# A change to a kernel

A Trainium2 kernel in Tile. Each change is traced through the code before it is run; then its result is given, and at the end why.

## The inputs

From the reference program:

~~~python
kernel_name = 'mk_prb_d1_jaxref_r4_2f3741'
_drawn_inputs = setup_inputs
def setup_inputs(seed: int=0):
    np.random.seed(seed)
    _w = jnp.asarray
    def _L0_attn_setup():
        import jax, jax.numpy as jnp
        import numpy as np
        B, N, C, H = (8, 1024, 256, 16)
        D = C // H
        EPS = 1e-12
        def _l2norm(x):
            n = jnp.sqrt(jnp.sum(x * x, axis=-1, keepdims=True))
            return x / jnp.maximum(n, EPS)
        key = jax.random.key(seed)
        ks = jax.random.split(key, 5)
        return {'x': jax.random.normal(ks[0], (B, N, C), dtype=jnp.float32), 'qkv_w': jax.random.normal(ks[1], (C, 3 * C), dtype=jnp.float32) * 0.02, 'qkv_b': jax.random.normal(ks[2], (3 * C,), dtype=jnp.float32) * 0.02, 'proj_w': jax.random.normal(ks[3], (C, C), dtype=jnp.float32) * 0.02, 'proj_b': jax.random.normal(ks[4], (C,), dtype=jnp.float32) * 0.02}
    _L0_attn_in = _L0_attn_setup()
    def _L0_ffn_setup():
        import jax, jax.numpy as jnp
        import numpy as np
        HIDDEN = 256
        INTER = 1024
        key = jax.random.key(seed)
        k1, k2, k3, k4, k5 = jax.random.split(key, 5)
        hidden_states = jax.random.normal(k1, (4, 512, HIDDEN), dtype=jnp.float32)
        W1 = jax.random.normal(k2, (HIDDEN, INTER), dtype=jnp.float32) * (1.0 / np.sqrt(HIDDEN))
        b1 = jax.random.normal(k3, (INTER,), dtype=jnp.float32) * 0.02
        W2 = jax.random.normal(k4, (INTER, HIDDEN), dtype=jnp.float32) * (1.0 / np.sqrt(INTER))
        b2 = jax.random.normal(k5, (HIDDEN,), dtype=jnp.float32) * 0.02
        return {'hidden_states': hidden_states, 'W1': W1, 'b1': b1, 'W2': W2, 'b2': b2}
    _L0_ffn_in = _L0_ffn_setup()
    _d = {'L0_attn_x': _L0_attn_in['x'], 'L0_attn_qkv_w': _L0_attn_in['qkv_w'], 'L0_attn_qkv_b': _L0_attn_in['qkv_b'], 'L0_attn_proj_w': _L0_attn_in['proj_w'], 'L0_attn_proj_b': _L0_attn_in['proj_b'], 'L0_ffn_W1': _L0_ffn_in['W1'], 'L0_ffn_b1': _L0_ffn_in['b1'], 'L0_ffn_W2': _L0_ffn_in['W2'], 'L0_ffn_b2': _L0_ffn_in['b2']}
    _x0 = _d['L0_attn_x']
    _d['L0_attn_x'] = jax.random.normal(jax.random.fold_in(jax.random.key(seed), 1), (8, 1024, 256), dtype=_x0.dtype)
    del _x0
    return _d
def setup_inputs(seed=0):
    import zlib
    import numpy as np
    out = dict(_drawn_inputs(seed))
    spreads = {}
    factors = {'L0_attn_proj_b': 6.418, 'L0_ffn_b1': 8.0, 'L0_ffn_b2': 6.418}
    for name, (base, spread) in spreads.items():
        noise = np.random.default_rng([zlib.crc32(name.encode()), seed]).standard_normal(out[name].shape)
        drawn = base * np.exp(spread * noise) if base else spread * noise
        out[name] = jnp.asarray(drawn.astype(out[name].dtype))
    for name, factor in factors.items():
        out[name] = (out[name] * factor).astype(out[name].dtype)
    return out
~~~

## The kernel

This version passes the check below.

~~~python
from contextlib import ExitStack
import concourse.bass as bass
import concourse.tile as tile
from concourse import mybir
from concourse.bass import ts
from concourse.masks import make_identity
from concourse._compat import with_exitstack
F32 = mybir.dt.float32
AF = mybir.ActivationFunctionType
ALU = mybir.AluOpType
AX = mybir.AxisListType
@with_exitstack
def kernel_body(
    ctx: ExitStack,
    tc: tile.TileContext,
    x: bass.AP,
    qkv_w: bass.AP,
    qkv_b: bass.AP,
    proj_w: bass.AP,
    proj_b: bass.AP,
    w1: bass.AP,
    b1: bass.AP,
    w2: bass.AP,
    b2: bass.AP,
    out: bass.AP,
):
    nc = tc.nc
    P = 128
    B, N, C = x.shape
    H, D = 16, 16
    assert H * D == C
    INTER = w1.shape[1]
    NT = N // P
    HT = NT // 2
    HN = N // 2
    KC = C // P
    FC = INTER // P
    G = P // D
    S = 32
    R = P // S
    NP, HP = NT // 2, HT // 2
    WARM = 15
    LN_EPS = 1e-5
    L2_EPS = 1e-12
    const = ctx.enter_context(tc.tile_pool(name="const", bufs=1))
    big = ctx.enter_context(tc.tile_pool(name="big", bufs=2))
    one = ctx.enter_context(tc.tile_pool(name="one", bufs=1))
    work = ctx.enter_context(tc.tile_pool(name="work", bufs=2))
    small = ctx.enter_context(tc.tile_pool(name="small", bufs=2))
    psum = ctx.enter_context(tc.tile_pool(name="psum", bufs=7, space=bass.MemoryType.PSUM))
    ps_mix = ctx.enter_context(tc.tile_pool(name="ps_mix", bufs=1, space=bass.MemoryType.PSUM))
    CJ = C // R
    def rows_v(v, b, n):
        return v[b].rearrange("(n p t) c -> n p t c", n=2, p=P)[n]
    def squares_v(v, b, n, j):
        return v[b].rearrange("(n s r t) (j c) -> n j s r t c", n=2, s=S, r=R, j=R)[n, j]
    def bank(shape, name):
        return psum.tile(shape, F32, tag="bank", name=name)
    xs, xqs, xns, xnTs, xSs, hTs, qks, qTs, mixes, Ms, hSs = ({} for _ in range(11))
    def load(b, cuts=(0, HT, NT)):
        if b not in xs:
            xs[b] = xns[b] = one.tile([P, NT, C], F32, tag=f"x{b % 2}", name=f"x_{b}")
        for i, j in zip(cuts, cuts[1:]):
            n = i // HT
            nc.sync.dma_start(
                out=xs[b][:, i:j, :],
                in_=rows_v(x, min(b, B - 1), n)[:, i - n * HT : j - n * HT, :],
            )
    def load_squares(b, halves=(0, 1)):
        xqs[b] = one.tile([P, 2, R, HT, CJ], F32, tag="xq", name=f"xq_{b}")
        for n in halves:
            for j in range(R):
                nc.sync.dma_start(out=xqs[b][ts(j, S), n], in_=squares_v(x, b, n, j))
    ctx.enter_context(tc.manual_schedule())
    wqkv_sb = const.tile([P, KC, 3 * C], F32, tag="wqkv", name="wqkv_sb")
    qkvb_sb = const.tile([P, 3 * C], F32, tag="qkvb", name="qkvb_sb")
    def load_wqkv(cols, queue=nc.sync):
        for k in range(KC):
            queue.dma_start(out=wqkv_sb[:, k, cols], in_=qkv_w[ts(k, P), cols])
    def load_qkvb(cols):
        nc.sync.dma_start(out=qkvb_sb[:, cols], in_=qkv_b[cols].partition_broadcast(P))
    of_qk, of_v = slice(0, 2 * C), slice(2 * C, 3 * C)
    load(0, (0, 1, 2, 4))
    load_qkvb(of_qk)
    load(0, (4, 6, 8))
    b1_rows = one.tile([FC, P], F32, tag="gT", name="b1_rows")
    nc.sync.dma_start(out=b1_rows, in_=b1.rearrange("(k p) -> k p", p=P))
    w1_sb = const.tile([P, KC, INTER], F32, tag="w1", name="w1_sb")
    for k in range(KC):
        nc.sync.dma_start(out=w1_sb[:, k, :], in_=w1[ts(k, P), :])
    load_wqkv(of_v)
    load_qkvb(of_v)
    projw_sb = const.tile([P, KC, C], F32, tag="projw", name="projw_sb")
    w2_sb = const.tile([P, FC, C], F32, tag="w2", name="w2_sb")
    ob = const.tile([P, 3, 2], F32, tag="ob", name="ob")
    def load_halves(dst, w):
        src = w.rearrange("(k p) (j m c) -> m j p k c", p=P, m=2, c=S)
        for m in range(2):
            for j in range(R):
                nc.sync.dma_start(out=dst[:, :, (m * R + j) * S : (m * R + j + 1) * S], in_=src[m, j])
    def load_rest():
        load_halves(projw_sb, proj_w)
        load_halves(w2_sb, w2)
        for i, v in enumerate((proj_b, b2)):
            for j in range(R):
                nc.sync.dma_start(
                    out=ob[ts(j, S), i, :],
                    in_=v.rearrange("(j m c) -> j c m", m=2, c=S)[j],
                )
    mean = one.tile([P, P], F32, tag="Mt", name="mean")
    nc.vector.memset(mean, 1.0 / P)
    ident = const.tile([P, P], F32, tag="ident", name="ident")
    make_identity(nc, ident)
    eps_sb = const.tile([P, 1], F32, tag="eps", name="eps_sb")
    nc.vector.memset(eps_sb, LN_EPS)
    root = const.tile([P, 1], F32, tag="root", name="root")
    nc.scalar.activation(root, eps_sb, AF.Sqrt)
    load_wqkv(of_qk, nc.scalar)
    ones = const.tile([P, 1], F32, tag="ones", name="ones")
    nc.vector.memset(ones, 1.0)
    blk = const.tile([P, G], F32, tag="blk", name="blk")
    nc.vector.tensor_reduce(blk, ident.rearrange("p (g d) -> p g d", d=D), AX.X, ALU.add)
    def sums_of_b(eng, blocks, t):
        b11, b12, b21, b22 = blocks
        for dst, p, q in (
            (t[0], b12, b11), (t[1], b22, t[0]), (b12, b22, b12), (t[2], b21, t[1]),
        ):
            eng.tensor_tensor(dst, p, q, ALU.subtract)
    def sums_of_a(eng, blocks, s1, s2, s4, s3=True):
        a11, a12, a21, a22 = blocks
        eng.tensor_tensor(s1, a21, a22, ALU.add)
        eng.tensor_tensor(s2, s1, a11, ALU.subtract)
        eng.tensor_tensor(s4, a12, s2, ALU.subtract)
        if s3:
            eng.tensor_tensor(a21, a11, a21, ALU.subtract)
    HM, FH, HC = INTER // 2, FC // 2, C // 2
    w1t = const.tile([P, 3, HM], F32, tag="w1t", name="w1t")
    w2t = const.tile([P, 3, FH, HC], F32, tag="w2t", name="w2t")
    def sums_of_w1():
        sums_of_b(
            nc.gpsimd, [w1_sb[:, k, ts(m, HM)] for k in range(2) for m in range(2)],
            [w1t[:, i, :] for i in range(3)],
        )
    def sums_of_w2():
        sums_of_b(
            nc.gpsimd, [w2_sb[:, ts(k, FH), ts(m, HC)] for k in range(2) for m in range(2)],
            [w2t[:, i, :, :] for i in range(3)],
        )
        nc.gpsimd.tensor_tensor(ob[:, 2, :], ob[:, 0, :], ob[:, 1, :], ALU.add)
    def halves(tt):
        return [tt[:, k, ts(n, HP), :, :] for n in range(2) for k in range(2)]
    def sums_of_x(b, part):
        a11, a12, a21, a22 = halves(xnTs[b])
        if part == 0:
            xSs[b] = [
                one.tile([P, HP, P, 2], F32, tag=f"xS{i}", name=f"xS{i}_{b}") for i in (1, 2)
            ]
            s1, s2 = xSs[b]
            nc.gpsimd.tensor_tensor(s1, a21, a22, ALU.add)
            nc.gpsimd.tensor_tensor(s2, s1, a11, ALU.subtract)
            if b > 0:
                s3_of_x(b)
        else:
            s4 = one.tile([P, HP, P, 2], F32, tag="xS4", name=f"xS4_{b}")
            nc.gpsimd.tensor_tensor(s4, a12, xSs[b][1], ALU.subtract)
            xSs[b].append(s4)
    def s3_of_x(b):
        a11, a12, a21, a22 = halves(xnTs[b])
        nc.gpsimd.tensor_tensor(a21, a11, a21, ALU.subtract)
    stats = {}
    def norm_stats(b, tiles):
        for _ in norm_stats_steps(b, tiles):
            pass
    def norm_stats_steps(b, tiles):
        xt, n = xs[b], len(tiles)
        st = work.tile([P, NT, 6], F32, tag="st", name=f"st_{b}_{tiles[0]}")[:, :n, :]
        mv = small.tile([P, NT, 2], F32, tag="mv", name=f"mv_{b}_{tiles[0]}")[:, :n, :]
        for i, t in enumerate(tiles):
            nc.vector.bn_stats(st[:, i, :], xt[:, t, :])
            yield
        for i in range(n):
            nc.vector.bn_aggr(mv[:, i, :], st[:, i, :])
        rstd = small.tile([P, NT], F32, tag="rstd", name=f"rstd_{b}_{tiles[0]}")[:, :n]
        nc.scalar.activation(rstd, mv[:, :, 1], AF.Sqrt, bias=eps_sb)
        for i, t in enumerate(tiles):
            stats[b, t] = i, mv, rstd
        yield
    def norm_scale(b, tiles, on_act):
        i, mv, rstd = stats[b, tiles[0]]
        nc.vector.reciprocal(rstd, rstd)
        if on_act:
            nmr = small.tile([P, NT], F32, tag="nmr", name=f"nmr_{b}_{i}")[:, : len(tiles)]
            nc.vector.scalar_tensor_tensor(nmr, mv[:, :, 0], -1.0, rstd, ALU.mult, ALU.mult)
            for t in tiles:
                stats[b, t] += (nmr,)
    def norm_apply(b, tiles):
        for t in tiles:
            xt, xn = xs[b][:, t, :], xns[b][:, t, :]
            i, mv, rstd, *nmr = stats.pop((b, t))
            if nmr:
                nc.scalar.activation(
                    xn, xt, AF.Identity, bias=nmr[0][:, i : i + 1], scale=rstd[:, i : i + 1]
                )
            else:
                nc.vector.tensor_scalar(
                    xn, xt, mv[:, i, 0:1], rstd[:, i : i + 1], ALU.subtract, ALU.mult
                )
    def turn_on_pe(dst, src, name, halves=(0, 1), copies=(nc.scalar.copy, nc.scalar.copy)):
        for h in halves:
            for kc in range(KC):
                tp = bank([P, HT, P], f"tp{name}_{h}_{kc}")
                for i in range(HT):
                    nc.tensor.transpose(tp[:, i, :], src[:, h * HT + i, ts(kc, P)], ident)
                copies[kc](
                    dst[:, kc, ts(h, HP), :, :].rearrange("p u m w -> p u w m"),
                    tp.rearrange("p (u w) m -> p u w m", w=2),
                )
    def turn(dst, src, name):
        sq = one.tile([P, R, KC, NP, S, 2], F32, tag="turn", name=f"turn_{name}")
        src = src[:, :, 0:C].rearrange("p (u w) (k j s) -> p j k u w s", w=2, k=KC, s=S)
        for j in range(R):
            nc.vector.transpose(sq[:, j, :, :, :, :].rearrange("p k u s w -> p k u w s"), src[:, j])
            for r in range(R):
                nc.sync.dma_start(
                    out=dst[ts(j, S), :, :, ts(r, S), :], in_=sq[ts(r, S), j, :, :, :, :]
                )
            yield
    turns = {}
    def turn_x(b):
        if b not in xnTs:
            xnTs[b] = big.tile([P, KC, NP, P, 2], F32, tag="xnT", name=f"xnT_{b}")
            turns["x", b] = turn(xnTs[b], xns[b], f"x_{b}")
        next(turns["x", b])
    def project(b, within={}, behind={}, held_to=0):
        xnT = xnTs[b]
        if b not in qks:
            qks[b] = one.tile([P, NT, 2 * C], F32, tag="qk", name=f"qk_{b}")
        qk = qks[b]
        late, held = [], []
        for h in range(2):
            ss = small.tile([P, HT, 2 * H], F32, tag="ssk" if h else "ssq", name=f"ss_{b}_{h}", bufs=1)
            for s in range(2):
                norms_of[b, h, s] = ss[:, :, ts(s, H)]
            for i in range(HT):
                t = h * HT + i
                pq = bank([P, 512], f"pq_{b}_{t}")
                for kc in range(KC):
                    nc.tensor.matmul(
                        pq, xnT[:, kc, t // 2, :, t % 2], wqkv_sb[:, kc, 0 : 2 * C],
                        start=(kc == 0), stop=(kc == KC - 1), skip_group_check=True,
                    )
                    if kc == 0:
                        within.get(t, lambda: None)()
                nc.vector.tensor_tensor(qk[:, t, :], pq, qkvb_sb[:, 0 : 2 * C], ALU.add)
                def square(t=t, ss=ss, i=i):
                    sq = work.tile([P, 2 * C], F32, tag="yt", name=f"sq_{b}_{t}")
                    nc.scalar.activation(sq, qk[:, t, :], AF.Square)
                    return lambda: nc.vector.tensor_reduce(
                        ss[:, i, :], sq.rearrange("p (g d) -> p g d", d=D), AX.X, ALU.add
                    )
                held.append(square)
                while held and t >= held_to:
                    late.append(held.pop(0)())
                    while len(late) > 1:
                        late.pop(0)()
                behind.get(t, lambda: None)()
        while late:
            late.pop(0)()
    norms_of = {}
    def invert(ss):
        nc.vector.tensor_scalar_max(ss, ss, L2_EPS * L2_EPS)
        nc.scalar.activation(ss, ss, AF.Sqrt)
        nc.vector.reciprocal(ss, ss)
    def norms_of_first(s):
        parts = [norms_of[0, h, s] for h in range(2)]
        for p in parts:
            nc.vector.tensor_scalar_max(p, p, L2_EPS * L2_EPS)
        yield
        for p in parts:
            nc.scalar.activation(p, p, AF.Sqrt)
        yield
        for p in parts:
            nc.vector.reciprocal(p, p)
        yield
    wt = const.tile([P, 3, C], F32, tag="wt", name="wt")
    dbias = const.tile([P, C], F32, tag="dbias", name="dbias")
    def sums_of_wqk():
        nc.gpsimd.tensor_tensor(dbias, qkvb_sb[:, 0:C], qkvb_sb[:, C : 2 * C], ALU.subtract)
        sums_of_b(
            nc.gpsimd, [wqkv_sb[:, k, ts(m, C)] for k in range(2) for m in range(2)],
            [wt[:, i, :] for i in range(3)],
        )
    def part_of_qk(b, n, g, m):
        return qks[b][:, n * HT + 2 * g : n * HT + 2 * g + 2, ts(m, C)]
    def squares_of(b, n, g, m, ss):
        sq = work.tile([P, 2, C], F32, tag="yt", name=f"sq_{b}_{n}_{g}_{m}")
        nc.scalar.activation(sq, part_of_qk(b, n, g, m), AF.Square)
        return lambda: nc.vector.tensor_reduce(
            ss[:, n * HT + 2 * g : n * HT + 2 * g + 2, :],
            sq.rearrange("p w (g d) -> p w g d", d=D), AX.X, ALU.add,
        )
    def project_by_sums(b):
        xnT, xS = xnTs[b], xSs[b]
        qks[b] = one.tile([P, NT, 2 * C], F32, tag="qk", name=f"qk_{b}")
        ss = small.tile([P, NT, H], F32, tag="ssk", name=f"ssk_{b}", bufs=1)
        a11, a12, s3, a22 = halves(xnT)
        s1, s2, s4 = xS
        b11, t3, b21, b22 = (wqkv_sb[:, k, ts(m, C)] for k in range(2) for m in range(2))
        t1, t2, t4 = (wt[:, i, :] for i in range(3))
        bq, bk = (
            qkvb_sb[:, ts(m, C)].unsqueeze(1).to_broadcast([P, 2, C]) for m in range(2)
        )
        def mm(dst, a, rhs, g, start, stop):
            for w in range(2):
                nc.tensor.matmul(
                    dst[:, w, :], a[:, g, :, w], rhs, start=start and w == 0, stop=stop,
                    skip_group_check=True,
                )
        def add(dst, p, q):
            nc.vector.tensor_tensor(dst, p, q, ALU.add)
            return dst
        def tmp(name, g):
            pool = work if name == "u2" else one
            return pool.tile([P, 2, C], F32, tag=name, name=f"{name}_q_{b}_{g}")
        banks = []
        for g, order in enumerate(("cade", "aedc")):
            banks.append({s: bank([P, 2, C], f"pq{s}_{b}_{g}") for s in order})
        u2s, late = [], []
        for g in range(2):
            a, c_, d, e = (banks[g][s] for s in "acde")
            mm(a, a11, b11, g, True, False)
            u1 = add(tmp("u1", g), a, bk)
            mm(e, s1, t1, g, True, False)
            mm(c_, s2, t2, g, True, True)
            u2 = add(tmp("u2", g), c_, u1)
            u2s.append(u2)
            mm(d, s3, t3, g, True, False)
            u3 = add(tmp("u3", g), d, u2)
            add(part_of_qk(b, 1, g, 1), e, u3)
            while late:
                late.pop(0)()
            late.append(squares_of(b, 1, g, 1, ss))
        for g in range(2):
            a, c_, d, e = (banks[g][s] for s in "acde")
            mm(a, a12, b21, g, False, True)
            add(part_of_qk(b, 0, g, 0), a, bq)
            mm(d, a22, t4, g, False, True)
            add(part_of_qk(b, 1, g, 0), d, u2s[g])
            mm(e, s4, b22, g, False, True)
            add(part_of_qk(b, 0, g, 1), e, u2s[g])
            while late:
                late.pop(0)()
            late.append(squares_of(b, 0, g, 1, ss))
        late.pop(0)()
        q1 = qks[b][:, HT:NT, 0:C]
        nc.gpsimd.tensor_tensor(
            q1, q1, dbias.unsqueeze(1).to_broadcast([P, HT, C]), ALU.add
        )
        invert(ss)
        for h in range(2):
            norms_of[b, h, 1] = ss[:, ts(h, HT), :]
            scale(nc.gpsimd, b, h, 1)
    def norms_of_q(b):
        ss = small.tile([P, NT, H], F32, tag="ssq", name=f"ssq_{b}", bufs=1)
        late = []
        for n in range(2):
            for g in range(2):
                late.append(squares_of(b, n, g, 0, ss))
                if len(late) == 2:
                    late.pop(0)()
        late.pop(0)()
        invert(ss)
        for h in range(2):
            norms_of[b, h, 0] = ss[:, ts(h, HT), :]
    def scale(eng, b, h, s):
        part = qks[b][:, ts(h, HT), ts(s, C)].rearrange("p t (g d) -> p t g d", d=D)
        eng.tensor_tensor(
            part, part,
            norms_of[b, h, s].unsqueeze(3).to_broadcast([P, HT, H, D]), ALU.mult,
        )
    def scale_q(b, h):
        scale(nc.vector, b, h, 0)
    def turn_q(b):
        if b not in qTs:
            qTs[b] = one.tile([P, KC, NP, P, 2], F32, tag="qT", name=f"qT_{b}")
            turns["q", b] = turn(qTs[b], qks[b], f"q_{b}")
        next(turns["q", b])
    def fold_bias_of_v():
        wv = wqkv_sb[:, :, of_v]
        of_rows = bank([P, C], "of_rows")
        nc.tensor.matmul(of_rows, mean, wv[:, 0, :], start=True, stop=True)
        yield
        a = one.tile([P, C], F32, tag="ksum", name="a")
        nc.vector.scalar_tensor_tensor(
            a, qkvb_sb[:, of_v], 1.0 / P, of_rows, ALU.mult, ALU.subtract
        )
        yield
        nc.vector.tensor_tensor(wv, wv, a.unsqueeze(1).to_broadcast([P, KC, C]), ALU.add)
        yield
    def shift(b):
        part = xns[b][:, :, 0:P]
        nc.scalar.activation(part, part, AF.Identity, bias=ones)
    def mix_g(b):
        qk, xn = qks[b], xns[b]
        gp = ps_mix.tile([P, KC, C], F32, tag="mix", name=f"gp_{b}")
        for f in range(KC):
            for t in range(NT):
                nc.tensor.matmul(
                    gp[:, f, :], xn[:, t, ts(f, P)], qk[:, t, C : 2 * C],
                    start=(t == 0), stop=(t == NT - 1),
                )
        gT = one.tile([P, KC, C], F32, tag="gT", name=f"gT_{b}")
        nc.scalar.copy(gT, gp)
        mixes[b] = gT
    gsums = {}
    def blocks_of_xn(b):
        return [xns[b][:, ts(n, HT), ts(f, P)] for f in range(KC) for n in range(2)]
    def blocks_of_kn(b):
        return [
            qks[b][:, ts(n, HT), C + f * P : C + (f + 1) * P] for n in range(2) for f in range(KC)
        ]
    def g_sums(b, part):
        a11, a12, a21, a22 = blocks_of_xn(b)
        b11, b12, b21, b22 = blocks_of_kn(b) if part else [None] * 4
        def tile_of(tag, name):
            return one.tile([P, HT, P], F32, tag=tag, name=f"g{name}_{b}")
        def sub(dst, p, q, op=ALU.subtract):
            nc.gpsimd.tensor_tensor(dst, p, q, op)
        if part == 0:
            s2 = tile_of("gs2", "s2")
            sub(a21, a11, a21)
            sub(s2, a22, a21)
            gsums[b] = [s2]
        elif part == 1:
            gs = one.tile([P, 4, HT, P], F32, tag="turn", name=f"gs_{b}")
            s1, s4, t1, t2 = (gs[:, i] for i in range(4))
            sub(t1, b12, b11)
            sub(s1, gsums[b][0], a11, ALU.add)
            sub(t2, b22, t1)
            sub(b12, b22, b12)
            gsums[b] += [s1, s4, t1, t2]
        else:
            s2, s1, s4, t1, t2 = gsums[b]
            t4 = tile_of("u1", "t4")
            sub(t4, b21, t2)
            sub(s4, a12, s2)
            gsums[b] = [s1, s2, s4, t1, t2, t4]
    def mix_g_by_sums(b):
        a11, a12, s3, a22 = blocks_of_xn(b)
        b11, t3, b21, b22 = blocks_of_kn(b)
        s1, s2, s4, t1, t2, t4 = gsums.pop(b)
        a = ps_mix.tile([P, P], F32, tag="mix", name=f"gpa_{b}")
        c_, d, e = (bank([P, P], f"gp{s}_{b}") for s in "cde")
        us = one.tile([P, 3, P], F32, tag="u3", name=f"u_g_{b}")
        def mm(dst, l, r, start, stop):
            for t in range(HT):
                nc.tensor.matmul(
                    dst, l[:, t, :], r[:, t, :], start=start and t == 0,
                    stop=stop and t == HT - 1, skip_group_check=True,
                )
        def add(dst, p, q):
            nc.vector.tensor_tensor(dst, p, q, ALU.add)
        mm(a, a11, b11, True, False)
        nc.scalar.copy(us[:, 0], a)
        mm(e, s1, t1, True, False)
        mm(c_, s2, t2, True, True)
        add(us[:, 1], c_, us[:, 0])
        mm(d, s3, t3, True, False)
        add(us[:, 2], d, us[:, 1])
        gT = one.tile([P, KC, C], F32, tag="gT", name=f"gT_{b}")
        add(gT[:, 1, P:C], e, us[:, 2])
        mm(a, a12, b21, False, True)
        nc.scalar.copy(gT[:, 0, 0:P], a)
        mm(d, a22, t4, False, True)
        add(gT[:, 1, 0:P], d, us[:, 1])
        mm(e, s4, b22, False, True)
        add(gT[:, 0, P:C], e, us[:, 1])
        mixes[b] = gT
    def mix_kv(b):
        gT = mixes.pop(b)
        kvp = ps_mix.tile([P, KC, P], F32, tag="mix", name=f"kvp_{b}")
        for c in range(KC):
            cols = slice(2 * C + c * P, 2 * C + (c + 1) * P)
            for f in range(KC):
                nc.tensor.matmul(
                    kvp[:, c, :], wqkv_sb[:, f, cols], gT[:, f, ts(c, P)],
                    start=(f == 0), stop=(f == KC - 1),
                )
        kvm = one.tile([P, KC, P], F32, tag="Mt", name=f"kvm_{b}")
        for c in range(KC):
            nc.vector.tensor_tensor(
                kvm[:, c, :].rearrange("p (g d) -> p g d", d=D),
                kvp[:, c, :].rearrange("p (g d) -> p g d", d=D),
                blk.unsqueeze(2).to_broadcast([P, G, D]), ALU.mult,
            )
        mixes[b] = kvm
    def mix_m(b):
        kvm = mixes.pop(b)
        mp = ps_mix.tile([P, KC, C], F32, tag="mix", name=f"mp_{b}")
        for c in range(KC):
            nc.tensor.matmul(mp[:, c, :], kvm[:, c, :], projw_sb[:, c, :], start=True, stop=True)
        M = one.tile([P, KC, C], F32, tag="M", name=f"M_{b}")
        Mt = one.tile([P, 3, HC], F32, tag="Mt", name=f"Mt_{b}")
        Ms[b] = M, Mt
        nc.vector.tensor_copy(M, mp)
        sums_of_b(
            nc.gpsimd, [M[:, k, ts(m, HC)] for k in range(2) for m in range(2)],
            [Mt[:, i, :] for i in range(3)],
        )
    def hidden(b):
        xnT, xS = xnTs[b], xSs[b]
        hT = one.tile([P, FC, NP, P, 2], F32, tag="hT", name=f"hT_{b}")
        hTs[b] = hT
        a11, a12, s3, a22 = halves(xnT)
        s1, s2, s4 = xS
        hSs[b] = hS = one.tile([P, 3, FH + 1, HP, P, 2], F32, tag="hS", name=f"hS_{b}")
        def mm(dst, lhsT, rhs, start, stop):
            nc.tensor.matmul(dst, lhsT, rhs, start=start, stop=stop, skip_group_check=True)
        def block(i, n, m):
            return hT[:, i + m * FH, ts(n, HP), :, :]
        def relu(i, n, m, src):
            fc = i + m * FH
            nc.scalar.activation(
                block(i, n, m), src, AF.Relu, bias=b1_sb[:, fc : fc + 1]
            )
        def add(dst, p, q):
            nc.vector.tensor_tensor(dst, p, q, ALU.add)
            return dst
        def tmp(name):
            pool = work if name[:2] == "u2" else one
            return pool.tile([P, HP, P, 2], F32, tag=name[:2], name=f"{name}_{b}")
        held = {}
        def first(i):
            a, c_, d = (bank([P, HP, P, 2], f"ph{s}_{b}_{i}") for s in "acd")
            lo = ts(i, P)
            mm(a, w1_sb[:, 0, lo], a11, True, False)
            u1 = tmp(f"u1_{i}")
            nc.scalar.copy(u1, a)
            mm(c_, w1t[:, 1, lo], s2, True, True)
            u2 = add(tmp(f"u2_{i}"), c_, u1)
            mm(d, w1_sb[:, 0, HM + i * P : HM + (i + 1) * P], s3, True, False)
            u3 = add(tmp(f"u3_{i}"), d, u2)
            held[i] = [a, d, u2, u3]
        def fifth(i):
            e = bank([P, HP, P, 2], f"phe_{b}_{i}")
            mm(e, w1t[:, 0, ts(i, P)], s1, True, False)
            relu(i, 1, 1, add(block(i, 1, 1), e, held[i].pop()))
            held[i].append(e)
        def last(i):
            a, d, u2, e = held.pop(i)
            lo = ts(i, P)
            mm(a, w1_sb[:, 1, lo], a12, False, True)
            relu(i, 0, 0, a)
            mm(d, w1t[:, 2, lo], a22, False, True)
            relu(i, 1, 0, add(block(i, 1, 0), d, u2))
            mm(e, w1_sb[:, 1, HM + i * P : HM + (i + 1) * P], s4, False, True)
            relu(i, 0, 1, add(block(i, 0, 1), e, u2))
        def sums_of_h(i):
            sums_of_a(
                nc.vector if b == B - 1 and i == FH - 1 else nc.gpsimd,
                [block(i, n, k) for n in range(2) for k in range(2)],
                *(hS[:, s, i] for s in range(3)),
            )
        by_sums = b < B - 1
        small_steps = first_steps(b) if b == 0 else later_steps(b)
        steps = [lambda: first(0), lambda: fifth(0)]
        for i in range(FH):
            if i + 1 < FH:
                steps += [lambda i=i: first(i + 1)]
            steps += [lambda i=i: last(i)]
            if i + 1 < FH:
                steps += [lambda i=i: fifth(i + 1)]
        of_h = {3: (0,), 6: (1,), 9: () if by_sums else (2,), 11: (2, 3) if by_sums else (3,)}
        for n, step in enumerate(steps):
            step()
            if by_sums and n == 10:
                sums_of_x(b + 1, 0)
            if by_sums and n == 11:
                sums_of_x(b + 1, 1)
            for i in of_h.get(n, ()):
                sums_of_h(i)
            for small in small_steps.get(n, ()):
                small()
    def first_steps(b):
        lo, hi, fold = range(HT), range(HT, NT), fold_bias_of_v()
        of_k, of_q = norms_of_first(1), norms_of_first(0)
        return {
            0: [lambda: load_squares(b), lambda: norm_apply(b + 1, lo)],
            1: [lambda: next(of_k)] * 3 + [lambda h=h: scale(nc.gpsimd, b, h, 1) for h in range(2)],
            2: [lambda: shift(b)],
            4: [
                lambda: norm_stats(b + 1, hi), lambda: norm_scale(b + 1, hi, True),
                lambda: norm_apply(b + 1, hi), lambda: next(of_q), lambda: next(of_q),
                lambda: next(of_q), lambda: mix_g(b), lambda: next(fold),
            ] + [lambda: turn_x(b + 1)] * R,
            5: [sums_of_w2, lambda: next(fold), lambda: next(fold)],
            6: [lambda: shift(b + 1), lambda: scale_q(b, 0)],
            7: [lambda: mix_kv(b)],
            8: [lambda: g_sums(b + 1, 0), lambda: scale_q(b, 1)],
            10: [lambda: mix_m(b)],
            11: [lambda: load(b + 2)],
        }
    def later_steps(b):
        return {
            0: [lambda: g_sums(b + 1, 0)] if b + 1 < B else [],
            1: [lambda: mix_kv(b)],
            2: [lambda: scale_q(b, 0)],
            3: [lambda: scale_q(b, 1)],
            4: [lambda: mix_m(b)],
            5: [lambda: turn_q(b)],
            6: [lambda: turn_q(b)],
            7: [lambda: turn_q(b)],
            8: [lambda: turn_q(b)],
            11: [lambda: sums_of_q(b)],
        }
    def sums_of_q(b):
        sums_of_a(
            nc.vector if b == B - 1 else nc.gpsimd,
            halves(qTs[b]), *(hSs[b][:, s, FH] for s in range(3)),
        )
    def product(dst, lhs, rhs, start, stop):
        for n, (l, r) in enumerate(zip(lhs, rhs)):
            nc.tensor.matmul(
                dst, l, r, start=start and n == 0, stop=stop and n == len(lhs) - 1,
                skip_group_check=True,
            )
    def second(b, early=lambda: None, between=lambda: None):
        xq, hT, hS, qT, (M, Mt) = xqs[b], hTs[b], hSs[b], qTs[b], Ms[b]
        a11, a12, s3, a22 = (
            [hT[:, i + k * FH, ts(n, HP), :, :] for i in range(FH)] + [qT[:, k, ts(n, HP), :, :]]
            for n in range(2) for k in range(2)
        )
        s1, s2, s4 = ([hS[:, s, i] for i in range(FH + 1)] for s in range(3))
        b11, t3, b21, b22 = (
            [w2_sb[:, i + k * FH, ts(m, HC)] for i in range(FH)] + [M[:, k, ts(m, HC)]]
            for k in range(2) for m in range(2)
        )
        t1, t2, t4 = ([w2t[:, s, i, :] for i in range(FH)] + [Mt[:, s, :]] for s in range(3))
        def tmp(name):
            pool = work if name in ("u2", "yt") else one
            return pool.tile([P, HP, P, 2], F32, tag=name, name=f"{name}_o_{b}")
        def add(dst, p, q):
            nc.vector.tensor_tensor(dst, p, q, ALU.add)
            return dst
        def turn_back(n, m, y):
            yt = tmp("yt").rearrange("p a b c -> p (a b c)").rearrange(
                "p (u w r c) -> p u w r c", w=2, r=R, c=S
            )
            nc.vector.transpose(
                yt.rearrange("p u w r c -> p u r w c"),
                y.rearrange("p u (s r) w -> p u r w s", r=R),
            )
            xh = xq[:, n, :, :, ts(m, S)].rearrange("p r t c -> p t r c")
            nc.gpsimd.tensor_tensor(xh, xh, yt.rearrange("p u w r c -> p (u w) r c"), ALU.add)
        def join(n, m, bank_, u):
            y = tmp("y")
            nc.vector.scalar_tensor_tensor(y, bank_, ob[:, 2, m : m + 1], u, ALU.add, ALU.add)
            turn_back(n, m, y)
        def store(n):
            for j in range(R):
                nc.sync.dma_start(out=squares_v(out, b, n, j), in_=xq[ts(j, S), n])
        def back_on_pe(m, y, tiles, name):
            tp = bank([P, HT, R, S], f"tp{name}_{b}")
            for t in tiles:
                nc.tensor.transpose(
                    tp[:, t].rearrange("p j c -> p (j c)"), y[:, t // 2, :, t % 2], ident
                )
            xh = xs[B].rearrange("p (n t) (j m c) -> n m p t j c", n=2, m=2, c=S)[1, m]
            at = slice(tiles[0], tiles[-1] + 1)
            nc.vector.tensor_tensor(xh[:, at], xh[:, at], tp[:, at], ALU.add)
        a, c_, d, e = (bank([P, HP, P, 2], f"po{s}_{b}") for s in "acde")
        if b < B - 1:
            parts = [lambda r: r]
        else:
            parts = [lambda r: r[:, 0], lambda r: r[:, 1, :, 0], lambda r: r[:, 1, :, 1]]
        ds = [parts[0](d)] + [
            part(bank([P, HP, P, 2], f"po{s}_{b}")) for s, part in zip("fg", parts[1:])
        ]
        product(a, b11, a11, True, False)
        u1 = tmp("u1")
        nc.scalar.copy(u1, a)
        product(c_, t2, s2, True, True)
        u2 = add(tmp("u2"), c_, u1)
        early()
        u3 = tmp("u3")
        for du, part in zip(ds, parts):
            product(du, t3, [part(r) for r in s3], True, False)
            add(part(u3), du, part(u2))
        between()
        product(e, t1, s1, True, False)
        if b < B - 1:
            join(1, 1, e, u3)
        else:
            y22 = tmp("u1")
            nc.vector.scalar_tensor_tensor(y22, e, ob[:, 2, 1:2], u3, ALU.add, ALU.add)
        yield
        product(a, b21, a12, False, True)
        y = tmp("y")
        nc.scalar.activation(y, a, AF.Identity, bias=ob[:, 2, 0:1])
        turn_back(0, 0, y)
        product(e, b22, s4, False, True)
        join(0, 1, e, u2)
        store(0)
        if b < B - 1:
            product(d, t4, a22, False, True)
            join(1, 0, d, u2)
            store(1)
        else:
            back_on_pe(1, y22, range(HT), "o22")
            y21 = tmp("y")
            def last_store(t, n):
                nc.scalar.dma_start(
                    out=rows_v(out, b, 1)[:, t : t + n, :], in_=xs[B][:, HT + t : HT + t + n, :]
                )
            for k in range(len(ds) + 1):
                if k < len(ds):
                    part = parts[k]
                    product(ds[k], t4, [part(r) for r in a22], False, True)
                    nc.vector.scalar_tensor_tensor(
                        part(y21), ds[k], ob[:, 2, 0:1], part(u2), ALU.add, ALU.add
                    )
                if k == 1:
                    back_on_pe(0, y21, (0, 1), "o21_0")
                    last_store(0, 2)
                elif k > 1:
                    back_on_pe(0, y21, (k,), f"o21_{k}")
                    last_store(k, 1)
        yield
    warm = bank([P, HT, P], "warm")
    nc.tensor.matmul(warm[:, 0, :], mean, mean, start=True, stop=True)
    def keep_warm(n):
        for i in range(n):
            nc.tensor.transpose(warm[:, i % HT, :], ident, ident)
    keep_warm(WARM)
    xnTs[0] = big.tile([P, KC, NP, P, 2], F32, tag="xnT", name="xnT_0")
    def turn_tile(t):
        tp = bank([P, KC, P], f"tpx_{t}")
        for kc in range(KC):
            nc.tensor.transpose(tp[:, kc, :], xns[0][:, t, ts(kc, P)], ident)
        nc.scalar.copy(xnTs[0][:, :, t // 2, :, t % 2], tp)
    def scale_and_apply(t):
        norm_scale(0, (t,), False)
        norm_apply(0, (t,))
    norm_stats(0, (0,))
    scale_and_apply(0)
    turn_tile(0)
    keep_warm(3)
    norm_stats(0, (1,))
    norm_stats(0, (2,))
    scale_and_apply(1)
    norm_stats(0, (3,))
    scale_and_apply(2)
    scale_and_apply(3)
    sums_of_w1()
    b1_sb = const.tile([P, FC], F32, tag="b1", name="b1_sb")
    def tiles_2_3():
        for t in (2, 3):
            turn_tile(t)
        norm_stats(0, (4, 5))
        norm_stats(0, (6, 7))
        norm_scale(0, (4, 5), True)
        norm_scale(0, (6, 7), True)
        norm_apply(0, (4, 5))
        norm_apply(0, (6, 7))
    def tiles_4_to_7():
        for t in range(HT, NT):
            turn_tile(t)
        b1_ps = bank([P, FC], "b1_ps")
        nc.tensor.transpose(b1_ps, b1_rows, ident[:FC, :FC])
        nc.vector.tensor_copy(b1_sb, b1_ps)
        sums_of_x(0, 0)
        sums_of_x(0, 1)
    load(1)
    of_next = norm_stats_steps(1, range(HT))
    project(
        0, {0: lambda: turn_tile(1), 1: tiles_2_3, 3: tiles_4_to_7},
        {t: lambda n=n: [next(of_next) for _ in range(n)] for t, n in ((4, 1), (5, 1), (6, 1), (7, 2))},
        3,
    )
    norm_scale(1, range(HT), True)
    s3_of_x(0)
    sums_of_wqk()
    load_rest()
    for b in range(B):
        if b > 0:
            load_squares(b, (0,) if b == B - 1 else (0, 1))
            if b + 2 < B:
                load(b + 2)
            if b == B - 1:
                load(B, (HT, NT))
        hidden(b)
        if b == 0:
            qTs[0] = one.tile([P, KC, NP, P, 2], F32, tag="qT", name="qT_0")
            turn_on_pe(qTs[0], qks[0], "q_0")
            sums_of_q(0)
        if b + 1 < B:
            project_by_sums(b + 1)
            g_sums(b + 1, 1)
            def early():
                if b + 2 < B:
                    norm_stats(b + 2, range(NT))
                    norm_scale(b + 2, range(NT), True)
            def between():
                g_sums(b + 1, 2)
                norms_of_q(b + 1)
            out_parts = second(b, early, between)
        else:
            out_parts = second(b)
        next(out_parts)
        if b + 1 < B:
            mix_g_by_sums(b + 1)
        if b + 2 < B:
            norm_apply(b + 2, range(NT))
            for _ in range(R):
                turn_x(b + 2)
        next(out_parts)
        if b + 2 < B:
            shift(b + 2)
_INS = [
    "L0_attn_x", "L0_attn_qkv_w", "L0_attn_qkv_b", "L0_attn_proj_w", "L0_attn_proj_b",
    "L0_ffn_W1", "L0_ffn_b1", "L0_ffn_W2", "L0_ffn_b2",
]
_OUTS = [((8, 1024, 256), "float32")]
def kernel(**inputs):
    import numpy as _np
    import concourse.bacc as _bacc
    import concourse.tile as _tile
    from concourse import mybir as _mybir
    from concourse.bass_utils import run_bass_kernel_spmd as _run
    nc = _bacc.Bacc("TRN2", target_bir_lowering=False, num_devices=1)
    arrays, args = {}, []
    for name in _INS:
        a = _np.ascontiguousarray(inputs[name])
        arrays[f"in_{name}_dram"] = a
        args.append(nc.dram_tensor(f"in_{name}_dram", a.shape, _mybir.dt.from_np(a.dtype), kind="ExternalInput").ap())
    for i, (shape, dtype) in enumerate(_OUTS):
        dt = _mybir.dt.from_np(_np.dtype(dtype))
        args.append(nc.dram_tensor(f"out_{i}_dram", shape, dt, kind="ExternalOutput").ap())
    with _tile.TileContext(nc) as tc:
        kernel_body(tc, *args)
    r = _run(nc, [arrays], core_ids=[0])
    got = tuple(r.results[0][f"out_{i}_dram"] for i in range(len(_OUTS)))
    return got[0]
~~~

## The check

Each version is built for the chip and then run in the instruction-level simulator with its race detector on. The run must end, and the outputs must be finite and agree with the reference within bounds. A version can fail by a data race, a semaphore race, a deadlock, NaN or inf, wrong values, a read of memory that it has not written, or a refusal by the build. The simulator fills memory that was never written with NaN and refuses most reads of bytes that still belong to an earlier tile. Tile gives a tile its slot at its first write; tiles of one tag take their slots in the order in which the code first writes them, while other ready work may be reordered; a deadlock over slots is found when the kernel is built.

## Change 1, to the kernel above

~~~diff
--- before.py
+++ after.py
@@ -99,8 +99,8 @@
             for j in range(R):
                 nc.sync.dma_start(out=dst[:, :, (m * R + j) * S : (m * R + j + 1) * S], in_=src[m, j])
     def load_rest():
+        load_halves(w2_sb, w2)
         load_halves(projw_sb, proj_w)
-        load_halves(w2_sb, w2)
         for i, v in enumerate((proj_b, b2)):
             for j in range(R):
                 nc.sync.dma_start(
@@ -146,6 +146,7 @@
             nc.gpsimd, [w2_sb[:, ts(k, FH), ts(m, HC)] for k in range(2) for m in range(2)],
             [w2t[:, i, :, :] for i in range(3)],
         )
+    def sum_of_biases():
         nc.gpsimd.tensor_tensor(ob[:, 2, :], ob[:, 0, :], ob[:, 1, :], ALU.add)
     def halves(tt):
         return [tt[:, k, ts(n, HP), :, :] for n in range(2) for k in range(2)]
@@ -205,16 +206,6 @@
                 nc.vector.tensor_scalar(
                     xn, xt, mv[:, i, 0:1], rstd[:, i : i + 1], ALU.subtract, ALU.mult
                 )
-    def turn_on_pe(dst, src, name, halves=(0, 1), copies=(nc.scalar.copy, nc.scalar.copy)):
-        for h in halves:
-            for kc in range(KC):
-                tp = bank([P, HT, P], f"tp{name}_{h}_{kc}")
-                for i in range(HT):
-                    nc.tensor.transpose(tp[:, i, :], src[:, h * HT + i, ts(kc, P)], ident)
-                copies[kc](
-                    dst[:, kc, ts(h, HP), :, :].rearrange("p u m w -> p u w m"),
-                    tp.rearrange("p (u w) m -> p u w m", w=2),
-                )
     def turn(dst, src, name):
         sq = one.tile([P, R, KC, NP, S, 2], F32, tag="turn", name=f"turn_{name}")
         src = src[:, :, 0:C].rearrange("p (u w) (k j s) -> p j k u w s", w=2, k=KC, s=S)
@@ -236,7 +227,7 @@
         if b not in qks:
             qks[b] = one.tile([P, NT, 2 * C], F32, tag="qk", name=f"qk_{b}")
         qk = qks[b]
-        late, held = [], []
+        late, held, adds = [], [], []
         for h in range(2):
             ss = small.tile([P, HT, 2 * H], F32, tag="ssk" if h else "ssq", name=f"ss_{b}_{h}", bufs=1)
             for s in range(2):
@@ -251,7 +242,13 @@
                     )
                     if kc == 0:
                         within.get(t, lambda: None)()
-                nc.vector.tensor_tensor(qk[:, t, :], pq, qkvb_sb[:, 0 : 2 * C], ALU.add)
+                adds.append(
+                    lambda t=t, pq=pq: nc.vector.tensor_tensor(
+                        qk[:, t, :], pq, qkvb_sb[:, 0 : 2 * C], ALU.add
+                    )
+                )
+                while adds and t > 0:
+                    adds.pop(0)()
                 def square(t=t, ss=ss, i=i):
                     sq = work.tile([P, 2 * C], F32, tag="yt", name=f"sq_{b}_{t}")
                     nc.scalar.activation(sq, qk[:, t, :], AF.Square)
@@ -299,7 +296,7 @@
             ss[:, n * HT + 2 * g : n * HT + 2 * g + 2, :],
             sq.rearrange("p w (g d) -> p w g d", d=D), AX.X, ALU.add,
         )
-    def project_by_sums(b):
+    def project_by_sums(b, within=()):
         xnT, xS = xnTs[b], xSs[b]
         qks[b] = one.tile([P, NT, 2 * C], F32, tag="qk", name=f"qk_{b}")
         ss = small.tile([P, NT, H], F32, tag="ssk", name=f"ssk_{b}", bufs=1)
@@ -330,6 +327,8 @@
             a, c_, d, e = (banks[g][s] for s in "acde")
             mm(a, a11, b11, g, True, False)
             u1 = add(tmp("u1", g), a, bk)
+            for step in within[g : g + 1]:
+                step()
             mm(e, s1, t1, g, True, False)
             mm(c_, s2, t2, g, True, True)
             u2 = add(tmp("u2", g), c_, u1)
@@ -378,8 +377,6 @@
             part, part,
             norms_of[b, h, s].unsqueeze(3).to_broadcast([P, HT, H, D]), ALU.mult,
         )
-    def scale_q(b, h):
-        scale(nc.vector, b, h, 0)
     def turn_q(b):
         if b not in qTs:
             qTs[b] = one.tile([P, KC, NP, P, 2], F32, tag="qT", name=f"qT_{b}")
@@ -593,19 +590,20 @@
                 lambda: norm_apply(b + 1, hi), lambda: next(of_q), lambda: next(of_q),
                 lambda: next(of_q), lambda: mix_g(b), lambda: next(fold),
             ] + [lambda: turn_x(b + 1)] * R,
-            5: [sums_of_w2, lambda: next(fold), lambda: next(fold)],
-            6: [lambda: shift(b + 1), lambda: scale_q(b, 0)],
+            5: [lambda: next(fold), lambda: next(fold), sums_of_wqk, sum_of_biases]
+            + [lambda h=h: scale(nc.gpsimd, b, h, 0) for h in range(2)],
+            6: [lambda: shift(b + 1)],
             7: [lambda: mix_kv(b)],
-            8: [lambda: g_sums(b + 1, 0), lambda: scale_q(b, 1)],
-            10: [lambda: mix_m(b)],
-            11: [lambda: load(b + 2)],
+            8: [lambda: g_sums(b + 1, 0)],
+            10: [lambda: mix_m(b), lambda: turn_q(b)],
+            11: [lambda: turn_q(b), lambda: load(b + 2)],
         }
     def later_steps(b):
         return {
             0: [lambda: g_sums(b + 1, 0)] if b + 1 < B else [],
             1: [lambda: mix_kv(b)],
-            2: [lambda: scale_q(b, 0)],
-            3: [lambda: scale_q(b, 1)],
+            2: [lambda: scale(nc.vector, b, 0, 0)],
+            3: [lambda: scale(nc.vector, b, 1, 0)],
             4: [lambda: mix_m(b)],
             5: [lambda: turn_q(b)],
             6: [lambda: turn_q(b)],
@@ -651,14 +649,16 @@
                 y.rearrange("p u (s r) w -> p u r w s", r=R),
             )
             xh = xq[:, n, :, :, ts(m, S)].rearrange("p r t c -> p t r c")
-            nc.gpsimd.tensor_tensor(xh, xh, yt.rearrange("p u w r c -> p (u w) r c"), ALU.add)
+            eng = nc.vector if b == B - 1 and m == 1 else nc.gpsimd
+            eng.tensor_tensor(xh, xh, yt.rearrange("p u w r c -> p (u w) r c"), ALU.add)
         def join(n, m, bank_, u):
             y = tmp("y")
             nc.vector.scalar_tensor_tensor(y, bank_, ob[:, 2, m : m + 1], u, ALU.add, ALU.add)
             turn_back(n, m, y)
         def store(n):
             for j in range(R):
-                nc.sync.dma_start(out=squares_v(out, b, n, j), in_=xq[ts(j, S), n])
+                queue = nc.scalar if b == B - 1 and j % 2 else nc.sync
+                queue.dma_start(out=squares_v(out, b, n, j), in_=xq[ts(j, S), n])
         def back_on_pe(m, y, tiles, name):
             tp = bank([P, HT, R, S], f"tp{name}_{b}")
             for t in tiles:
@@ -742,12 +742,20 @@
         norm_scale(0, (t,), False)
         norm_apply(0, (t,))
     norm_stats(0, (0,))
-    scale_and_apply(0)
-    turn_tile(0)
-    keep_warm(3)
-    norm_stats(0, (1,))
+    norm_scale(0, (0,), False)
+    i, mv, rstd = stats.pop((0, 0))
+    for kc in range(KC):
+        part = xs[0][:, 0, ts(kc, P)]
+        nc.vector.tensor_scalar(part, part, mv[:, i, 0:1], rstd[:, i : i + 1], ALU.subtract, ALU.mult)
+    norm_stats_1 = norm_stats_steps(0, (1,))
+    for kc in range(KC):
+        tp = bank([P, P], f"tpx_0_{kc}")
+        nc.tensor.transpose(tp, xns[0][:, 0, ts(kc, P)], ident)
+        nc.scalar.copy(xnTs[0][:, kc, 0, :, 0], tp)
+        next(norm_stats_1)
+    keep_warm(2)
+    scale_and_apply(1)
     norm_stats(0, (2,))
-    scale_and_apply(1)
     norm_stats(0, (3,))
     scale_and_apply(2)
     scale_and_apply(3)
@@ -756,12 +764,10 @@
     def tiles_2_3():
         for t in (2, 3):
             turn_tile(t)
-        norm_stats(0, (4, 5))
-        norm_stats(0, (6, 7))
-        norm_scale(0, (4, 5), True)
-        norm_scale(0, (6, 7), True)
-        norm_apply(0, (4, 5))
-        norm_apply(0, (6, 7))
+        for pair in ((4, 5), (6, 7)):
+            norm_stats(0, pair)
+            norm_scale(0, pair, True)
+            norm_apply(0, pair)
     def tiles_4_to_7():
         for t in range(HT, NT):
             turn_tile(t)
@@ -778,9 +784,9 @@
         3,
     )
     norm_scale(1, range(HT), True)
+    load_rest()
     s3_of_x(0)
-    sums_of_wqk()
-    load_rest()
+    sums_of_w2()
     for b in range(B):
         if b > 0:
             load_squares(b, (0,) if b == B - 1 else (0, 1))
@@ -790,11 +796,13 @@
                 load(B, (HT, NT))
         hidden(b)
         if b == 0:
-            qTs[0] = one.tile([P, KC, NP, P, 2], F32, tag="qT", name="qT_0")
-            turn_on_pe(qTs[0], qks[0], "q_0")
-            sums_of_q(0)
+            def last_turn():
+                turn_q(0)
+                sums_of_q(0)
+            project_by_sums(1, [lambda: turn_q(0), last_turn])
+        elif b + 1 < B:
+            project_by_sums(b + 1)
         if b + 1 < B:
-            project_by_sums(b + 1)
             g_sums(b + 1, 1)
             def early():
                 if b + 2 < B:
~~~

### Trace

1. Hunks in order.
 - `load_rest` loads `w2_sb` before `projw_sb`.
 - The bias sum into `ob[:, 2, :]` becomes its own function, `sum_of_biases`.
 - `turn_on_pe` is removed.
 - `project` queues its bias adds in `adds` and drains the queue when `t > 0`.
 - `project_by_sums` takes `within` and runs one step after each `u1` of the first `g` loop.
 - `scale_q` is removed.
 - `first_steps` gains `sums_of_wqk`, `sum_of_biases`, q scaling on gpsimd, and `turn_q(b)` at steps 10 and 11. `later_steps` calls `scale` directly.
 - `turn_back` and `store` choose another engine or queue in the last batch.
 - Tile 0's prologue is split by `kc`, and `tiles_2_3` works by pairs.
 - `load_rest` and `sums_of_w2` move to just after `project(0)`, and `sums_of_wqk` leaves that place.
 - Batch 0's PE turn of q becomes four `turn_q(0)` calls, two of them inside `project_by_sums(1)`. Tags concerned: `qk`, `turn`, `qT`, `hS`.

2. Are the weights loaded and unspoiled when the sums run? `load_rest()` is now followed by `s3_of_x(0)` and `sums_of_w2()`, so the gpsimd sums on `w2_sb` follow their DMA writes in the code. `sum_of_biases` runs at step 5 and reads `ob` columns 0 and 1, which `load_rest` wrote. Column 2 is first read in `second(0)`. `sums_of_wqk` rewrites the q and k columns of `wqkv_sb` in place. `project(0)` has finished reading the originals, and `project_by_sums(1)` reads the sums after step 5. The fold touches only `of_v`. These orders hold.

3. Does `adds` lose a bias add? At t=0 the add is queued and not drained. At t=1 the list holds two and both run. At t=2 through 7 each runs at once. The squares start at `t >= held_to` with `held_to` 3, after the adds for tiles 0 to 3. The default arguments `t=t, pq=pq` fix the values. At most two `pq` banks wait together, plus the `tpx` bank, out of seven. This closes.

4. Is the prologue complete for tiles 0 and 1? `norm_stats(0, (0,))` and `norm_scale` set `mv` and `rstd`, and `stats.pop((0, 0))` returns exactly three items because `on_act` is False. Both `kc` halves of `xs[0][:, 0]` are scaled, transposed and copied to `xnTs[0][:, kc, 0, :, 0]`. `norm_stats_1` has two yields for one tile: after `bn_stats`, and after the `Sqrt` with the `stats` entry made. The two `next` calls reach both, so `scale_and_apply(1)` finds `stats[0, 1]`. Each pair in `tiles_2_3` is applied before the next pair's statistics, so `mv` and `rstd` with two buffers suffice.

5. Is q normalised before it is turned? The three `next(of_q)` calls stand in step 4. Step 5 scales q on gpsimd for both halves, and all operands are in SBUF. `mix_g(0)` reads only columns `C : 2 * C`. The first `turn_q(0)` is at step 10. The values are ready.

6. Which call does which part of the turn? `turn` yields once per `j`, with R = 4. `hidden` has 2 + 3·3 + 1 = 12 steps, numbered 0 to 11, so steps 10 and 11 exist. Step 10 issues j=0 and step 11 issues j=1. `within[0]` issues j=2, and `within[1]`, `last_turn`, issues j=3 followed by `sums_of_q(0)`. Each part issues `nc.vector.transpose(..., src[:, j])`, where `src` is a view of `qks[0]`. Four `next` calls meet four yields, so there is no StopIteration.

7. Is the `turn` slot free? `turn_x(1)` ends its four parts at step 4, before `q_0` is first written at step 10. The next user is `gs` in `g_sums(1, 1)`, after `project_by_sums(1)` returns. In that tag the order is sound.

8. Is the `qk` slot free when `project_by_sums(1)` writes it? `qks[0]` is `one.tile(..., tag="qk", name="qk_0")`, and `qks[1]` is `one.tile([P, NT, 2 * C], F32, tag="qk", name=f"qk_{b}")`. The pool is `one`, with `bufs=1`, so both batches share one slot. The slot goes to `qk_1` at its first write and needs the release of `qk_0`, which depends on every accessor of `qk_0`.

9. The first `g` loop by hand for b=1.
 - g=0: matmul `a`; vector add for `u1`; `within[0]` issues the vector transpose j=2 from `qk_0`; matmuls `e` and `c_`; vector add `u2`; matmul `d`; vector add `u3`; then `add(part_of_qk(b, 1, g, 1), e, u3)`, a vector write to `qks[1][:, 4:6, C:2C]`. This is the first write of `qk_1`. Then `squares_of` reads `qk_1` on the scalar engine.
 - g=1: matmul `a`; vector add `u1`; `within[1]` calls `last_turn`, whose vector transpose j=3 reads `qk_0`.
 So the last reader of `qk_0` stands after the first writer of `qk_1`, both on the vector engine.

10. Could the reader move ahead of the writer? The body enters `tc.manual_schedule()` before these instructions, which points to the written order being kept on each engine. The implementation of that mode is not printed. The Trainium skill's ScalarE, VectorE and GpSimdE queues are strict FIFO (PSUM page), so once the order is fixed nothing behind the blocked add can pass it. The add waits for `qk_0` to be released, the release waits for the j=3 transpose, and the transpose stands behind the add: a cycle. Disjoint columns do not help, since the slot is released as a whole tile. Only a free scheduler hoisting the transpose would break the cycle.

11. Does the unmodified order avoid this for other batches? For b ≥ 1, `later_steps` turns q wholly in steps 5 to 8, before `project_by_sums(b + 1)`. The cycle is therefore confined to batch 0, where `within` is not empty.

12. Remaining places. `sums_of_q(0)` writes `hS[:, s, FH]`, and `second(0)` reads it later. `load(2)` on the sync queue at step 11 reuses `x0`, whose last readers in `mix_g(0)` were issued at step 4, so it does not block the later turn DMAs. In the last batch `turn_back` uses `nc.vector` with SBUF operands on all partitions, and stores on `nc.scalar` are HWDGE copies read after those adds. No operand there is illegal, and the ordering is a tile dependency.

13. Weighing. The weights, the prologue and the last-batch engine changes close. The one fault is the single `qk` slot: its new owner is first written at g=0 while the old owner is still read at g=1 on the same in-order engine. Under the kept order it is certain and is met at the build, before any value is computed. The remaining doubt is whether the builder would reorder it. The forecast is a deadlock over the slot of tag `qk`.

Verdict before the run: it deadlocks (chance of passing: 7 in 100).

### Result

The version deadlocked.

~~~text
DeadlockException: Deadlock detected!
Tile qk_1_611 (needed by I-640, InstTensorTensor from kernel.py::317) is waiting for a slot of tag 'qk' of pool 'one' (bufs=1); all of that tag's slots are held by qk_0_186.
If the tiles on a line above must be live at the same time, raise bufs= for their tag or give some of them another tag.
  line 847, in kernel: with _tile.TileContext(nc) as tc:
~~~

## Trying a fix

Step 9 found it: `qk_1_611` is `qks[1]`, `qk_0_186` is `qks[0]`, and I-640 is the tensor-tensor add that first writes `qk_1`. The repair must issue the j=3 transpose before that add, so `last_turn` now issues both remaining parts at g=0.

~~~diff
--- before.py
+++ after.py
@@ -799,6 +799,7 @@
             def last_turn():
                 turn_q(0)
+                turn_q(0)
                 sums_of_q(0)
-            project_by_sums(1, [lambda: turn_q(0), last_turn])
+            project_by_sums(1, [last_turn])
         elif b + 1 < B:
             project_by_sums(b + 1)
~~~

Parts j=2 and j=3 now read `qk_0` after the g=0 `u1`, before any write of `qk_1`, and need only the q scaling of step 5. The slice for g=1 is empty, and four `next` calls still meet four yields. No tile or slot is added. `sums_of_q(0)` waits only for the turn DMAs. The remaining risk is a second fault, hidden because the build stopped, in the moved prologue or weight sums. Chance of passing: 88 in 100.

The patched version passed the check.

The pass confirms that the order is cured under the check; the version was not run on a chip. The patch gives up the split: j=3 is no longer issued at g=1, and both transposes now stand before the `u2` add of g=0. The printed code shows no second place to mend, since only batch 0 fills `within`. The other hunks ran together, so none is proven alone.

## Why change 1 failed

The deciding rule comes from the check's text: a tile takes its slot at its first write. With one buffer for the tag, every access to the old tile must therefore be able to finish without waiting for the new tile's first write; where the two share an engine whose written order is kept, as under `tc.manual_schedule()` here, the access must stand ahead of that write.

Before the change, `turn_on_pe` issued all its reads of `qks[0]` before `project_by_sums(1)` began, which kept that order.

On a chip. The build stops while the instructions are being ordered, so no program exists and nothing reaches a chip.

The trace in hindsight. Step 9 decided it, and step 10 closed the cycle; step 6's count of twelve steps and four yields holds. Two side remarks are wrong, without touching the verdict. Step 2 says that `sums_of_wqk` rewrites the q and k columns of `wqkv_sb` in place; `sums_of_b` overwrites only `b12`, the k columns of chunk 0, and its other results go to `wt`. Step 3 counts one `tpx` bank beside the two `pq` banks, where `tiles_2_3` writes two; the count still stays within seven. Step 10 rested on `tc.manual_schedule()`, whose code is not printed, and left open whether the j=3 transpose might be moved ahead; the result settles that the builder did not save this order. The patched version passes with the lines weighed in steps 2 to 5 left as the change wrote them.

To carry over. When accesses to an old tile are moved into code that first writes the tile which takes over its slot, run the loop by hand. Where the written order is kept on each engine, as under `tc.manual_schedule()`, check that no access to the old tile stands behind that first write on the same engine, or waits for an instruction that does.
